# A change to a kernel

A Trainium2 kernel in raw Bass. Each change is traced through the code before it is run; then its result is given, and at the end why.

## The inputs

The reference program's inputs, by name, type and shape:

~~~text
x: float32 [32, 32, 512]
ctx_768: float32 [32, 257, 384]
mask_BxS2_bf1: bool [32, 257]
L0_xattn_Wq: float32 [512, 512]
L0_xattn_Wk: float32 [384, 512]
L0_xattn_Wv: float32 [384, 512]
L0_xattn_Wo: float32 [512, 512]
L0_attn_Wq: float32 [512, 512]
L0_attn_Wk: float32 [512, 512]
L0_attn_Wv: float32 [512, 512]
L0_attn_Wo: float32 [512, 512]
L0_attn_bo: float32 [512]
L0_ffn_n1_w: float32 [512]
L0_ffn_qkv_w: float32 [1536, 512]
L0_ffn_o_w: float32 [512, 512]
L0_ffn_n2_w: float32 [512]
L0_ffn_gate_w: float32 [8, 512]
L0_ffn_up_w: float32 [2048, 512]
L0_ffn_down_w: float32 [512, 2048]
~~~

## The kernel

This version passes the check below. Parts that the changes do not touch are left out, as marked.

~~~python
from contextlib import ExitStack
import concourse.bass as bass
from concourse import mybir
F32 = mybir.dt.float32
F32R = mybir.dt.float32r
U8 = mybir.dt.uint8
ALU = mybir.AluOpType
ACT = mybir.ActivationFunctionType
AX = mybir.AxisListType
P = 128
D = 512
KC = D // P
CC = 3
HD = 32
SEQ = 32
NB = 32
KEYS = 257
MAIN = KEYS - 1
PAIRS = NB // 2
TILES = NB * SEQ // P
HALVES = 2
HT = TILES // HALVES
HALF = HT * P
HPAIRS = PAIRS // HALVES
# ... lines 25 to 31 left out
UNITS = ["x_wo", "a_v", "a_k", "a_q", "a_wo", "f_v", "f_k", "f_q", "f_wo",
         "up0", "up1", "down0", "down1", "up2", "up3", "down2", "down3"]
NU = len(UNITS)
RING = 3
# ... lines 36 to 39 left out
USES = 52 // 2
FREES = 36 // 2
class Chain:
    def __init__(self, eng, sem):
        self.eng, self.sem, self.base, self.n = eng, sem, 0, 0
    def step(self, ins):
        ins.then_inc(self.sem, 1)
        self.n += 1
    def wait(self):
        self.eng.wait_ge(self.sem, self.base + self.n)
    def enter(self, i, per):
        self.before, self.per = self.base + self.n, per
# ... lines 52 to 55 left out
def wait(eng, sem, value):
    if not isinstance(value, int) or value > 0:
        eng.wait_ge(sem, value)
def stand_alone(eng, passed):
    eng.sem_inc(passed, 1)
def product(pe, out, left, right, first, last):
# ... lines 62 to 67 stand in the diff
    with ExitStack() as stack:
        banks = {}
# ... lines 70 to 80 stand in the diff
        def sb(name, shape, dt=F32):
            return stack.enter_context(nc.sbuf_tensor(name, shape, dt))
        def sem(name):
            return stack.enter_context(nc.semaphore(name))
        def split_pair(name, shape):
            return sb(name + "_hi", shape, F32R), sb(name + "_lo", shape, F32R)
        proj = [banks["proj0"], banks["proj1"]]
# ... lines 88 to 94 stand in the diff
        k_last = sb("k_last", [P, KC, NB])
        v_last = sb("v_last", [NB, 4, 4, HD])
        v_last_all = sb("v_last_all", [P, NB, P])
        ctx_raw = [sb(f"ctx_raw{i}", [P, CC, 512]) for i in range(2)]
        ctx_s = [split_pair(f"ctx{i}", [P, CC, 512]) for i in range(2)]
# ... lines 100 to 122 left out
        passed_pool, passed_dve, passed_sp = sem("passed_pool"), sem("passed_dve"), sem("passed_sp")
        w_in = [sem(f"w_in{i}") for i in range(3)]
        w_hi, w_lo = sem("w_hi"), sem("w_lo")
# ... lines 126 to 131 left out
        x_in = sem("x_in")
# ... lines 133 to 146 left out
        heads_out = [sem(f"heads_out{i}") for i in range(2)]
        block = stack.enter_context(nc.Block())
        @block.sync
        def _(sp):
# ... lines 151 to 159 left out
            def store_heads(t, par):
                q = 2 * t + par
                sp.wait_ge(heads_ready, q + 1)
                stand_alone(sp, passed_sp)
                sp.dma_start(heads_dram[bass.ds(q, 1)].rearrange("o p n -> (o p) n"), heads_t[par][:]
                             ).then_inc(heads_out[par], 16)
            sp.dma_start(last_raw[:], ctx_last).then_inc(last_in, 16)
            sp.dma_start(wk_raw[:], wk).then_inc(w_in[0], 16)
            load_pair(0, 0)
            sp.dma_start(x_raw[:], x_tiles[0]).then_inc(x_in, 16)
            sp.dma_start(wv_raw[:], wv).then_inc(w_in[1], 16)
            sp.dma_start(wq_raw[:], wq).then_inc(w_in[2], 16)
# ... lines 172 to 174 left out
            sp.wait_ge(last_v_done, 1)
            sp.dma_start(vlast_dram.rearrange("b a n -> b (a n)"),
                         v_last[:].rearrange("b a g d -> b (a g d)")).then_inc(vlast_out, 16)
            sp.wait_ge(vlast_out, 16)
            for a in range(4):
# ... lines 180 to 185 stand in the diff
                sp.dma_start(x_raw[:], x_tiles[bass.ds(t + 1, 1)].rearrange("o p d -> (o p) d")
                             ).then_inc(x_in, 16)
                for par in range(2):
                    sp.wait_ge(ctx_ready, 2 * t + par + 1)
                    stand_alone(sp, passed_sp)
                    load_pair(t + 1, par)
                    sp.wait_ge(mask_ready, 2 * t + par + 1)
# ... lines 193 to 198 stand in the diff
                sp.wait_ge(heads_out[par], 16 * TILES)
        @block.gpsimd
        def _(pool):
            chain = Chain(pool, pool_step)
            def split_ctx(t, par):
                q = 2 * t + par
                wait(pool, s_read, 8 * q - 6)
# ... lines 206 to 209 left out
                wait(pool, v_full[1], 2 * q - 2)
                pool.wait_ge(ctx_in[par], 16 * t + 16)
                hi, lo = ctx_s[par]
                stand_alone(pool, passed_pool)
                chain.step(pool.tensor_scalar(hi[:], ctx_raw[par][:], 1.0, None, ALU.mult))
                chain.wait()
                pool.tensor_tensor(lo[:], ctx_raw[par][:], hi[:].bitcast(F32), ALU.subtract
                                   ).then_inc(ctx_ready, 1)
            def root(t):
# ... lines 219 to 221 left out
                chain.wait()
# ... lines 223 to 227 left out
            chain.wait()
# ... lines 229 to 242 left out
        def _(act):
            def copy_k(t, par, j):
                q = 2 * t + par
                act.wait_ge(k_full[0], 2 * q + j + 1)
                act.activation(k_t[par][:, 2 * j, :, 0:MAIN],
                               proj[0][:].rearrange("p (b n) -> p b n", b=2), ACT.Copy).then_inc(k_done[0], 1)
            def copy_v(t, par, j):
                q = 2 * t + par
                act.wait_ge(v_full[0], 2 * q + j + 1)
                act.activation(v_sb[par][:, j, 0, :], proj[0][:], ACT.Copy).then_inc(v_done[0], 1)
# ... lines 253 to 265 left out
            def copy_xt(t):
                act.wait_ge(xt_full, t + 1)
                act.activation(x_t[0][:].rearrange("p c n -> p (c n)"), tr[0][:], ACT.Copy).then_inc(xt_hi, 1)
# ... lines 269 to 275 left out
            for n, (raw, parts) in enumerate(((wk_raw, wk_s), (wv_raw, wv_s), (wq_raw, wq_s))):
                act.wait_ge(w_in[n], 16)
                act.activation(parts[0][:], raw[:], ACT.Copy).then_inc(w_hi, 1)
                if n == 0:
                    act.wait_ge(last_in, 16)
                    act.wait_ge(last_zero, 2)
                    act.activation(last_s[0][:, :, 0:NB], last_raw[:], ACT.Copy).then_inc(w_hi, 1)
# ... lines 283 to 319 left out
        def _(dve):
# ... lines 321 to 352 left out
            def norm_stats(t):
                dve.wait_ge(x_in, 16 * t + 16)
                chain.step(dve.bn_stats(stats[:], x_raw[:]))
                chain.wait()
# ... lines 357 to 377 left out
            def finish_heads(t, par):
                q = 2 * t + par
                dve.wait_ge(exp_done, 2 * q + 2)
                chain.step(dve.reciprocal(r_denom[:], denom[:].rearrange("p b g -> p (b g)")))
                chain.step(dve.tensor_tensor(
                    last_part[:], probs[:, :, :, MAIN].rearrange("p b g -> p (b g)").unsqueeze(2).to_broadcast([P, 8, HD]),
                    v_last_all[:, bass.ds(2 * q, 2), :].rearrange("p b (g d) -> p (b g) d", g=4), ALU.mult))
                chain.wait()
                dve.wait_ge(pv_full, 2 * q + 2)
                for b in range(2):
                    for a in range(4):
                        rows = slice(32 * a, 32 * a + 32)
                        part = dve.tensor_tensor(
                            heads[rows, 4 * b:4 * b + 4, :],
                            out_bank[b][rows, :].rearrange("p (g n) -> p g n", g=4)[:, :, rows],
                            last_part[rows, 4 * b:4 * b + 4, :], ALU.add)
                part.then_inc(pv_read, 1)
                dve.wait_ge(pv_read, q + 1)
                chain.step(dve.tensor_tensor(heads[:], heads[:], r_denom[:].unsqueeze(2).to_broadcast([P, 8, HD]), ALU.mult))
                chain.wait()
                wait(dve, heads_out[par], 16 * t)
                dve.transpose(heads_t[par][:], heads[:].rearrange("p n d -> p (n d)")).then_inc(heads_ready, 1)
# ... lines 400 to 402 left out
            for n, (raw, parts) in enumerate(((wk_raw, wk_s), (last_raw, last_s), (wv_raw, wv_s), (wq_raw, wq_s))):
                dve.wait_ge(w_hi, n + 1)
                cols = NB if n == 1 else D
                dve.tensor_tensor(parts[1][:, :, 0:cols], raw[:], parts[0][:, :, 0:cols].bitcast(F32), ALU.subtract
                                  ).then_inc(w_lo, 1)
# ... lines 408 to 424 left out
            def even_pair(t, more):
# ... lines 426 to 431 left out
                copy_pt(t, 0, 0)
                copy_pt(t, 0, 1)
# ... lines 434 to 441 stand in the diff
                even_pair(t, True)
                mask_max(t, 1)
# ... lines 444 to 447 left out
                last_key(t + 1, 0)
                copy_q(t + 1)
# ... lines 450 to 457 stand in the diff
            copy_pt(TILES - 1, 1, 0)
            copy_pt(TILES - 1, 1, 1)
            finish_heads(TILES - 1, 1)
        @block.tensor
        def _(pe):
            def keys(t, par, js):
                q = 2 * t + par
                pe.wait_ge(ctx_ready, q + 1)
                for j in js:
                    for bank in range(2):
                        g = 2 * j + bank
                        if j == 0:
                            wait(pe, v_done[bank], 2 * q)
                        else:
                            pe.wait_ge(k_done[bank], 2 * q + 1)
                        for c in range(CC):
# ... lines 474 to 482 stand in the diff
                        else:
                            pe.wait_ge(v_done[bank], 2 * q + 1)
                        at = slice(MAIN * b + P * bank, MAIN * b + P * bank + P)
                        for c in range(CC):
                            last = product(pe, proj[bank][:], [s[:, c, at] for s in ctx_s[par]],
                                           [w[:, c, :] for w in wv_s], c == 0, c == CC - 1)
                        last.then_inc(v_full[bank], 1)
# ... lines 490 to 500 left out
            def transpose_x(t):
                pe.wait_ge(x_hat_ready, t + 1)
                wait(pe, pt_done[0], 4 * t - 2)
# ... lines 504 to 506 left out
            def queries(t):
                pe.wait_ge(xt_lo, t + 1)
                wait(pe, pt_done[1], 4 * t - 2)
# ... lines 510 to 518 left out
            def transpose_probs(t, par):
                q = 2 * t + par
                for b in range(2):
                    pe.wait_ge(exp_done, 2 * q + b + 1)
                    for c in range(2):
                        wait(pe, pt_done[c], 2 * q + b)
# ... lines 525 to 527 left out
            def attend(t, par):
# ... lines 529 to 531 left out
                wait(pe, pv_read, q)
# ... lines 533 to 541 left out
            pe.wait_ge(w_lo, 2)
# ... lines 543 to 547 left out
            pe.wait_ge(w_lo, 3)
# ... lines 549 to 556 left out
            pe.wait_ge(w_lo, 4)
# ... lines 558 to 560 left out
            values(0, 0)
            def even_pair(t):
# ... lines 563 to 570 stand in the diff
                transpose_x(t + 1)
                keys(t + 1, 0, (0,))
                queries(t + 1)
                keys(t + 1, 0, (1,))
# ... lines 575 to 590 stand in the diff
        def sem(name):
            return stack.enter_context(nc.semaphore(name))
        def split_pair(name, shape):
            return sb(name + "_hi", shape, F32R), sb(name + "_lo", shape, F32R)
        proj = [banks["proj0"], banks["proj1"]]
        tr = [banks["tr0"], banks["tr1"]]
        score_bank = [banks["s0"], banks["s1"]]
# ... lines 598 to 609 stand in the diff
        v_tok = sb("v_tok", [P, HT, D])
        masked = sb("masked", [P, 16, SEQ])
        pr = sb("pr", [P, 16, SEQ])
        pt_diag = [sb(f"pt_diag{i}", [P, 16, P]) for i in range(2)]
        causal = sb("causal", [P, SEQ])
        act_buf = [sb(f"act_buf{i}", [P, HALF]) for i in range(2)]
# ... lines 616 to 629 left out
        top = sb("top", [P, HT, NE])
        g_small = sb("g_small", [P, 5, HT])
        weight = sb("weight", [P, HT])
# ... lines 633 to 642 stand in the diff
        t_full = [sem(f"t_full{i}") for i in range(2)]
        t_hi, x_hat_ready = sem("t_hi"), sem("c_x_hat_ready")
        t_free = [sem(f"t_free{i}") for i in range(2)]
        heads_hi, heads_lo = sem("heads_hi"), sem("heads_lo")
# ... lines 647 to 654 left out
        down_full, down_read, final, stored = sem("down_full"), sem("down_read"), sem("final"), sem("stored")
        def proj_full(n, h):
            return p_full[n % 2], USES * h + n // 2 + 1
# ... lines 658 to 707 stand in the diff
                stand_alone(pool, passed_pool)
                chain.step(pool.tensor_scalar(root_in[:, 0, t:t + 1], mean_var[:, t, 1:2], LN_EPS, None, ALU.add))
                chain.wait()
                pool.tensor_tensor(rstd[:, 0, t:t + 1], root_in[:, 0, t:t + 1], minus_half[:], ALU.pow
                                   ).then_inc(rstd_ready, 1)
            def root_square(h, stage, t):
                pool.wait_ge(square_ready, 8 * h + 4 * (stage - 1) + t + 1)
                stand_alone(pool, passed_pool)
                chain.step(pool.tensor_scalar(root_in[:, 1, t:t + 1], square_sum[:, t:t + 1], 1.0 / D, RMS_EPS,
                                              ALU.mult, ALU.add))
                chain.wait()
                pool.tensor_tensor(rstd[:, 1, t:t + 1], root_in[:, 1, t:t + 1], minus_half[:], ALU.pow
                                   ).then_inc(rms_ready, 1)
# ... lines 721 to 747 stand in the diff
                root_var(h, 1, 2)
                root_square(h, 1, 1)
                root_var(h, 1, 3)
# ... lines 751 to 764 stand in the diff
                act.activation(xt_s[0][:, :, t * P:(t + 1) * P],
                               tr[n % 2][:].rearrange("p (c n) -> p c n", c=KC), ACT.Copy).then_inc(t_hi, 1)
            def copy_v(h, layer, t):
                n = USE_V[layer] + t
                act.wait_ge(*proj_full(n, h))
                act.activation(v_tok[:, t, :], proj[n % 2][:], ACT.Copy).then_inc(p_free[n % 2], 1)
            def copy_kq(h, layer, m):
# ... lines 772 to 779 left out
                act.activation(q_t[m % 2][:], proj[1][:], ACT.Copy).then_inc(p_free[1], 1)
# ... lines 781 to 783 left out
            def high_heads(h, layer, m):
                n = 4 * layer + m
                act.wait_ge(at_full[n % 2], 4 * h + n // 2 + 1)
                act.activation(heads_s[0][:, m, :], out_bank[n % 2][:], ACT.Copy).then_inc(heads_hi, 1)
            def square(h, stage, t):
# ... lines 789 to 792 left out
                act.wait_ge(square_ready, 8 * h + 4 * (stage - 1) + t)
                act.activation(act_buf[0][:], y[:, t, :], ACT.Square, accum_out=square_sum[:, t:t + 1]
                               ).then_inc(square_ready, 1)
            def attention(h, layer):
                for m in range(KC):
                    copy_kq(h, layer, m)
                    if m >= 1:
# ... lines 800 to 830 stand in the diff
                copy_v(h, 1, 1)
# ... lines 832 to 837 stand in the diff
                high_xt(h, 2, 0)
                square(h, 2, 2)
                high_xt(h, 2, 1)
                square(h, 2, 3)
                high_xt(h, 2, 2)
# ... lines 843 to 848 stand in the diff
                            n = USE_UP[f] + j
                            act.wait_ge(*proj_full(n, h))
# ... lines 851 to 854 left out
                        if j:
                            act.wait_ge(silu_ready, 16 * h + 8 * f + j)
                            act.activation(h_s[0][:, j - 1, :], act_buf[(j - 1) % 2][:], ACT.Copy, scale=0.5
                                           ).then_inc(h_hi, 1)
# ... lines 859 to 869 stand in the diff
            def low_xt(h, stage, t):
                n = 4 * stage + t
                at = slice(t * P, (t + 1) * P)
# ... lines 873 to 878 stand in the diff
                dve.tensor_tensor(heads_s[1][:, m, :], out_bank[n % 2][:], heads_s[0][:, m, :].bitcast(F32),
                                  ALU.subtract).then_inc(heads_lo, 1)
            def add_res(h, stage, t):
# ... lines 882 to 887 stand in the diff
                    chain.step(dve.bn_stats(stats[:, t, :], row))
                    chain.wait()
                    stand_alone(dve, passed_dve)
                    dve.bn_aggr(mean_var[:, t, :], stats[:, t, :]).then_inc(var_ready, 1)
            def layer_norm(h, stage, t):
                dve.wait_ge(rstd_ready, 8 * h + 4 * stage + t + 1)
                if stage == 0:
                    dve.tensor_scalar(x_hat[t % 2][:], res[:, t, :], mean_var[:, t, 0:1], rstd[:, 0, t:t + 1],
                                      ALU.subtract, ALU.mult).then_inc(x_hat_ready, 1)
                    chain.step(dve.tensor_tensor(res[:, t, :], res[:, t, :], bo_all[:], ALU.add))
                else:
                    dve.tensor_scalar(y[:, t, :], res[:, t, :], mean_var[:, t, 0:1], rstd[:, 0, t:t + 1],
                                      ALU.subtract, ALU.mult).then_inc(y_ready, 1)
            def rms_norm(h, stage, t):
                dve.wait_ge(rms_ready, 8 * h + 4 * (stage - 1) + t + 1)
# ... lines 903 to 905 left out
            def softmax(h, layer, m):
# ... lines 907 to 909 left out
                if layer == 1:
                    chain.step(dve.tensor_tensor(masked[:], bank, causal[:].unsqueeze(1).to_broadcast([P, 16, SEQ]), ALU.add))
                    chain.wait()
                    bank = masked[:]
                chain.step(dve.tensor_reduce(row_max[:], bank, AX.X, ALU.max))
                chain.wait()
                dve.tensor_tensor(pr[:], bank, row_max[:].unsqueeze(2).to_broadcast([P, 16, SEQ]), ALU.subtract
                                  ).then_inc(shifted, 1)
            def softmax_end(h, layer, m):
# ... lines 919 to 921 left out
                chain.wait()
                if layer == 0:
                    chain.step(dve.tensor_scalar(den[:], den[:], DEN_EPS, None, ALU.add))
                    chain.wait()
                chain.step(dve.reciprocal(r_den[:], den[:]))
                chain.wait()
                chain.step(dve.tensor_tensor(pr[:], pr[:], r_den[:].unsqueeze(2).to_broadcast([P, 16, SEQ]), ALU.mult))
                chain.wait()
# ... lines 930 to 940 left out
            def gate_top(h):
# ... lines 942 to 945 left out
                chain.wait()
                chain.step(dve.tensor_copy(g_small[:, 0, :], top[:, :, 0]))
                chain.wait()
                dve.tensor_tensor(top[:], top[:], g_small[:, 0, :].unsqueeze(2).to_broadcast([P, HT, NE]),
                                  ALU.subtract).then_inc(top_ready, 1)
            def gate_weight(h):
# ... lines 952 to 954 left out
                chain.wait()
                chain.step(dve.reciprocal(g_small[:, 3, :], g_small[:, 1, :]))
                chain.wait()
                chain.step(dve.tensor_tensor(g_small[:, 2, :], g_small[:, 2, :], g_small[:, 3, :], ALU.mult))
                chain.wait()
                chain.step(dve.tensor_scalar(g_small[:, 4, :], g_small[:, 2, :], TOPK_EPS, None, ALU.add))
                chain.wait()
                chain.step(dve.reciprocal(g_small[:, 3, :], g_small[:, 4, :]))
                chain.wait()
                dve.tensor_tensor(weight[:], g_small[:, 2, :], g_small[:, 3, :], ALU.mult).then_inc(weight_ready, 1)
# ... lines 965 to 970 left out
            def low_h(h, f, j):
                k = 8 * f + j
                dve.wait_ge(h_hi, 16 * h + k + 1)
                dve.scalar_tensor_tensor(h_s[1][:, j, :], act_buf[j % 2][:], 0.5, h_s[0][:, j, :].bitcast(F32),
                                         ALU.mult, ALU.subtract).then_inc(h_lo, 1)
            def add_down(h, f, t):
                dve.wait_ge(down_full, 8 * h + 4 * f + t + 1)
                dve.scalar_tensor_tensor(y[:, t, :], down_bank[t][:], weight[:, t:t + 1], y[:, t, :],
                                         ALU.mult, ALU.add).then_inc(down_read, 1)
            dve.wait_ge(const_in, 48)
# ... lines 981 to 999 stand in the diff
                        low_xt(h, 0, t - 2)
# ... lines 1001 to 1010 stand in the diff
                rms_norm(h, 1, 0)
# ... lines 1012 to 1031 left out
                for f in range(2):
# ... lines 1033 to 1040 left out
                    for t in range(HT):
                        add_down(h, f, t)
                        if f == 1:
                            dve.wait_ge(down_read, 8 * h + 4 * f + t + 1)
                            dve.tensor_tensor(y[:, t, :], y[:, t, :], res[:, t, :], ALU.add).then_inc(final, 1)
            chain.leave(HALVES)
        @block.tensor
        def _(pe):
            def project(h, stage, t):
# ... lines 1050 to 1059 stand in the diff
                                   [s[:, c, :] for s in w], c == 0, c == KC - 1)
                last.then_inc(p_full[n % 2], 1)
            def transpose_x(h, stage, t):
                n = 4 * stage + t
# ... lines 1064 to 1068 left out
            def values(h, layer, t):
                n = USE_V[layer] + t
                u = (1, 5)[layer]
                if t == 0:
                    pe.wait_ge(unit_ready, 2 * NU * h + 2 * u + 2)
                pe.wait_ge(t_free[t % 2], 6 * h + (4 * layer + t) // 2 + 1)
                pe.wait_ge(*proj_free(n, h))
                for c in range(KC):
                    last = product(pe, proj[n % 2][:], [s[:, c, t * P:(t + 1) * P] for s in xt_s],
                                   [s[:, c, :] for s in unit_s[u % RING]], c == 0, c == KC - 1)
                last.then_inc(p_full[n % 2], 1)
            def features(h, u, n, m):
                if m == 0:
                    pe.wait_ge(unit_ready, 2 * NU * h + 2 * u + 2)
# ... lines 1083 to 1090 left out
                last.then_inc(p_full[n % 2], 1)
# ... lines 1092 to 1095 left out
            def scores(h, layer, m):
# ... lines 1097 to 1104 left out
                for t in range(HT):
                    for b in range(4):
                        rows = slice(32 * b, 32 * b + 32)
                        last = pe.matmul(score_bank[n % 2][rows, t * P:(t + 1) * P],
                                         q_t[m % 2][:, t * P + 32 * b:t * P + 32 * b + 32],
                                         k_diag[m % 2][:, 4 * t + b, :], start=True, stop=True)
                last.then_inc(sc_full[n % 2], 1)
            def attend(h, layer, m):
                n = 4 * layer + m
                pe.wait_ge(pt_ready, 8 * h + n + 1)
# ... lines 1115 to 1121 stand in the diff
                        last = pe.matmul(out_bank[n % 2][rows, t * P:(t + 1) * P],
                                         v_tok[:, t, m * P + 32 * a:m * P + 32 * a + 32],
                                         pt_diag[m % 2][:, 4 * t + a, :], start=True, stop=True)
# ... lines 1125 to 1153 left out
            def down(h, f):
                for d in range(2):
                    u = (11, 15)[f] + d
                    pe.wait_ge(unit_ready, 2 * NU * h + 2 * u + 2)
                    pe.wait_ge(h_lo, 16 * h + 8 * f + 4 * d + 4)
                    for t in range(HT):
                        if d == 0 and f == 0:
# ... lines 1161 to 1167 stand in the diff
                            last = product(pe, down_bank[t][:], [s[:, 4 * d + c, t * P:(t + 1) * P] for s in h_s],
                                           [s[:, c, :] for s in unit_s[u % RING]],
                                           d == 0 and c == 0, d == 1 and c == KC - 1)
                        if d == 1:
                            last.then_inc(down_full, 1)
                        elif t == HT - 1:
                            last.then_inc(down_half, 1)
            pe.wait_ge(gate_ready, 2)
# ... lines 1176 to 1253 left out
~~~

## The check

Each version is built for the chip and then run in the instruction-level simulator with its race detector on. The run must end, and the outputs must be finite and agree with the reference within bounds. A version can fail by a data race, a semaphore race, a deadlock, NaN or inf, wrong values, a read of memory that it has not written, or a refusal by the build. The simulator fills memory that was never written with NaN and refuses most reads of bytes that still belong to an earlier tile.

## Change 1, to the kernel above

~~~diff
--- before.py
+++ after.py
@@ -62,6 +62,16 @@
     pe.matmul(out, left[0], right[0], start=first, stop=False)
     pe.matmul(out, left[0], right[1], start=False, stop=False)
     return pe.matmul(out, left[1], right[0], start=False, stop=last)
+class Shared:
+    def __init__(self, nc, stack):
+        self.raw = stack.enter_context(nc.sbuf_tensor("raw", [P, KC, D], F32))
+        self.heads_raw = stack.enter_context(nc.sbuf_tensor("heads_raw", [P, KC, HALF], F32R))
+        self.unit_in = [stack.enter_context(nc.semaphore(f"unit_in{i}")) for i in range(2)]
+        self.heads_in = stack.enter_context(nc.semaphore("c_heads_in"))
+def load_heads(sp, shared, heads_dram, h):
+    sp.dma_start(shared.heads_raw[:].bitcast(F32).rearrange("p t d -> p (t d)").rearrange("p (q n) -> p q n", q=HPAIRS),
+                 heads_dram.rearrange("(h q) p n -> h p q n", h=HALVES)[bass.ds(h, 1)]
+                 .rearrange("o p q n -> (o p) q n")).then_inc(shared.heads_in, 16)
 def build(nc, x, ctx_main, ctx_last, mask, wq, wk, wv, units, gate, n1, n2, bo, out):
     heads_dram = nc.dram_tensor("heads_scratch", (PAIRS, P, 256), F32, kind="Internal").ap()
     vlast_dram = nc.dram_tensor("vlast_scratch", (NB, 4, P), F32, kind="Internal").ap()
@@ -70,11 +80,12 @@
         for name in ("proj0", "proj1", "tr0", "tr1", "s0", "s1", "o0", "o1"):
             banks[name] = stack.enter_context(nc.psum_tensor(name, [P, 512], F32))
         ident = stack.enter_context(nc.sbuf_tensor("ident", [P, P], F32))
-        cross_attention(nc, banks, ident, x, ctx_main, ctx_last, mask, wq, wk, wv,
-                        heads_dram, vlast_dram)
-        rest_of_layer(nc, banks, ident, x, heads_dram, units, gate, n1, n2, bo, out)
-def cross_attention(nc, banks, ident, x, ctx_main, ctx_last, mask, wq, wk, wv,
-                    heads_dram, vlast_dram):
+        shared = Shared(nc, stack)
+        cross_attention(nc, banks, ident, shared, x, ctx_main, ctx_last, mask, wq, wk, wv,
+                        heads_dram, vlast_dram, units)
+        rest_of_layer(nc, banks, ident, shared, x, heads_dram, units, gate, n1, n2, bo, out)
+def cross_attention(nc, banks, ident, shared, x, ctx_main, ctx_last, mask, wq, wk, wv,
+                    heads_dram, vlast_dram, units):
     x_tiles = x.rearrange("(t p) d -> t p d", p=P)
     mask_pairs = mask.rearrange("(q b) j -> q b j", b=2)
     with ExitStack() as stack:
@@ -88,7 +99,7 @@
         tr = [banks["tr0"], banks["tr1"]]
         score_bank = [banks["s0"], banks["s1"]]
         out_bank = [banks["o0"], banks["o1"]]
-        wk_raw, wv_raw, wq_raw = sb("wk_raw", [P, CC, D]), sb("wv_raw", [P, CC, D]), sb("wq_raw", [P, KC, D])
+        wk_raw, wv_raw, wq_raw = sb("wk_raw", [P, CC, D]), sb("wv_raw", [P, CC, D]), shared.raw
         wk_s, wv_s, wq_s = split_pair("wk", [P, CC, D]), split_pair("wv", [P, CC, D]), split_pair("wq", [P, KC, D])
         last_raw = sb("ctx_last_raw", [P, CC, NB])
         last_s = split_pair("ctx_last", [P, CC, P])
@@ -180,6 +191,10 @@
                 sp.dma_start(v_last_all[32 * a:32 * a + 32],
                              vlast_dram[:, a, :].unsqueeze(0).to_broadcast([SEQ, NB, P])
                              ).then_inc(vlast_in, 16)
+            sp.wait_ge(w_lo, 4)
+            for v in range(2):
+                sp.dma_start(shared.raw[:, 2 * v:2 * v + 2, :], units[0, :, 2 * v:2 * v + 2, :]
+                             ).then_inc(shared.unit_in[v], 16)
             with sp.Fori(0, TILES - 1) as t:
                 sp.wait_ge(x_hat_ready, t + 1)
                 stand_alone(sp, passed_sp)
@@ -193,6 +208,9 @@
                     stand_alone(sp, passed_sp)
                     load_mask(t + 1, par)
                     store_heads(t, par)
+            for par in range(2):
+                sp.wait_ge(heads_out[par], 16 * TILES // HALVES)
+            load_heads(sp, shared, heads_dram, 0)
             for par in range(2):
                 store_heads(TILES - 1, par)
             for par in range(2):
@@ -434,8 +452,8 @@
                 if more:
                     norm_apply(t + 1)
                 copy_v(t, 1, 0)
+                finish_heads(t, 0)
                 copy_v(t, 1, 1)
-                finish_heads(t, 0)
             chain.enter(0, 7)
             with dve.Fori(0, TILES - 1) as t:
                 chain.base = chain.before + 7 * t
@@ -450,8 +468,8 @@
                 copy_pt(t, 1, 0)
                 copy_pt(t, 1, 1)
                 copy_v(t + 1, 0, 0)
+                finish_heads(t, 1)
                 copy_v(t + 1, 0, 1)
-                finish_heads(t, 1)
             chain.leave(TILES - 1)
             even_pair(TILES - 1, False)
             mask_max(TILES - 1, 1)
@@ -474,9 +492,9 @@
                             last = product(pe, proj[bank][:], [w[:, c, g * P:(g + 1) * P] for w in wk_s],
                                            [s[:, c, :] for s in ctx_s[par]], c == 0, c == CC - 1)
                         last.then_inc(k_full[bank], 1)
-            def values(t, par):
-                q = 2 * t + par
-                for b in range(2):
+            def values(t, par, bs=(0, 1)):
+                q = 2 * t + par
+                for b in bs:
                     for bank in range(2):
                         if b == 0:
                             pe.wait_ge(k_done[bank], 2 * q + 2)
@@ -563,8 +581,9 @@
                 scores(t, 0)
                 keys(t, 1, (0, 1))
                 transpose_probs(t, 0)
-                values(t, 1)
+                values(t, 1, (0,))
                 attend(t, 0)
+                values(t, 1, (1,))
             with pe.Fori(0, TILES - 1) as t:
                 even_pair(t)
                 scores(t, 1)
@@ -575,16 +594,16 @@
                 transpose_q(t + 1)
                 pe.wait_ge(q_diag_ready, 2 * t + 4)
                 transpose_probs(t, 1)
-                values(t + 1, 0)
+                values(t + 1, 0, (0,))
                 attend(t, 1)
+                values(t + 1, 0, (1,))
             even_pair(TILES - 1)
             scores(TILES - 1, 1)
             transpose_probs(TILES - 1, 1)
             attend(TILES - 1, 1)
-def rest_of_layer(nc, banks, ident, x, heads_dram, units, gate, n1, n2, bo, out):
+def rest_of_layer(nc, banks, ident, shared, x, heads_dram, units, gate, n1, n2, bo, out):
     x_halves = x.rearrange("(h t p) d -> h p t d", h=HALVES, p=P)
     out_halves = out.rearrange("(h t p) d -> h p t d", h=HALVES, p=P)
-    heads_halves = heads_dram.rearrange("(h q) p n -> h p q n", h=HALVES)
     with ExitStack() as stack:
         def sb(name, shape, dt=F32):
             return stack.enter_context(nc.sbuf_tensor(name, shape, dt))
@@ -598,12 +617,12 @@
         out_bank = [banks["o0"], banks["o1"]]
         down_bank = score_bank + out_bank
         gate_bank, gate_t_bank = score_bank
-        unit_raw = [sb(f"unit_raw{i}", [P, 2, D]) for i in range(2)]
+        unit_raw = [shared.raw[:, 2 * i:2 * i + 2, :] for i in range(2)]
         unit_s = [split_pair(f"unit{i}", [P, KC, D]) for i in range(RING)]
         res = sb("res", [P, HT, D])
         y = sb("y", [P, HT, D])
         heads_s = split_pair("heads_s", [P, KC, HALF])
-        xt_s = split_pair("xt_s", [P, KC, HALF])
+        xt_s = sb("xt_s_hi", [P, KC, HALF], F32R), shared.heads_raw
         x_hat = [sb(f"c_x_hat{i}", [P, D]) for i in range(2)]
         q_t = [sb(f"q_t{i}", [P, HALF]) for i in range(2)]
         k_diag = [sb(f"k_diag{i}", [P, 16, P]) for i in range(2)]
@@ -633,10 +652,10 @@
         passed_pool, passed_dve, passed_pe = sem("c_passed_pool"), sem("c_passed_dve"), sem("c_passed_pe")
         passed_sp = sem("c_passed_sp")
         const_in, gate_in = sem("const_in"), sem("gate_in")
-        const_ready, gate_ready = sem("const_ready"), sem("gate_ready")
-        unit_in = [sem(f"unit_in{i}") for i in range(2)]
-        unit_ready, down_half = sem("unit_ready"), sem("down_half")
-        x_in, heads_in = sem("c_x_in"), sem("c_heads_in")
+        const_ready, kdiag_ready, gate_ready = sem("const_ready"), sem("kdiag_ready"), sem("gate_ready")
+        unit_in, heads_in = shared.unit_in, shared.heads_in
+        unit_hi, unit_ready, down_half = sem("unit_hi"), sem("unit_ready"), sem("down_half")
+        x_in = [sem(f"c_x_in{i}") for i in range(HT)]
         pool_step, dve_step = sem("c_pool_step"), sem("c_dve_step")
         p_full = [sem(f"p_full{i}") for i in range(2)]
         p_free = [sem(f"p_free{i}") for i in range(2)]
@@ -658,50 +677,61 @@
         def proj_free(n, h):
             return p_free[n % 2], FREES * h + n // 2
         def unit_used(u, h):
+            if u < 0:
+                return ((down_half, 2 * h), (down_full, 8 * h), (p_full[1], USES * h))[u + RING]
             last_use = {0: 3, 1: 7, 2: 14, 3: 15, 4: 19, 5: 23, 6: 30, 7: 31, 8: 35, 9: 39, 10: 43, 13: 47, 14: 51}
             if u in last_use:
                 return proj_full(last_use[u], h)
             if u in (11, 15):
                 return down_half, 2 * h + (1 if u == 11 else 2)
             return down_full, 8 * h + (4 if u == 12 else 8)
+        heads_raw = shared.heads_raw[:].bitcast(F32).rearrange("p t d -> p (t d)")
         block = stack.enter_context(nc.Block())
         @block.sync
         def _(sp):
             def load_unit(h, u):
                 for v in range(2):
-                    wait(sp, unit_ready, 2 * NU * h + (2 * u + v - 1 if u else 0))
-                    sp.dma_start(unit_raw[v][:], units[u, :, 2 * v:2 * v + 2, :]).then_inc(unit_in[v], 16)
+                    wait(sp, unit_ready, 2 * (NU * h + u) + v - 1)
+                    sp.dma_start(unit_raw[v], units[u, :, 2 * v:2 * v + 2, :]).then_inc(unit_in[v], 16)
+            def half(h):
+                for u in range(1, NU):
+                    load_unit(h, u)
+            def store(h, t):
+                sp.wait_ge(final, 4 * h + t + 1)
+                stand_alone(sp, passed_sp)
+                sp.dma_start(out_halves[bass.ds(h, 1), :, t, :].rearrange("o p d -> (o p) d"), y[:, t, :]
+                             ).then_inc(stored, 16)
+            def load_x(h, t):
+                sp.dma_start(res[:, t, :], x_halves[bass.ds(h, 1), :, t, :].rearrange("o p d -> (o p) d")
+                             ).then_inc(x_in[t], 16)
+            for t in range(HT):
+                load_x(0, t)
             sp.dma_start(gate_raw[:], gate).then_inc(gate_in, 16)
             for row, vector in ((n1_all, n1), (n2_all, n2), (bo_all, bo)):
                 sp.dma_start(row[:], vector.unsqueeze(0).to_broadcast([P, D])).then_inc(const_in, 16)
-            with sp.Fori(0, HALVES) as h:
-                load_unit(h, 0)
-                sp.wait_ge(stored, 64 * h)
+            with sp.Fori(0, HALVES - 1) as h:
+                half(h)
+                load_unit(h + 1, 0)
+                sp.wait_ge(p_full[1], USES * (h + 1))
                 stand_alone(sp, passed_sp)
-                sp.dma_start(y[:].rearrange("p t d -> p (t d)").rearrange("p (q n) -> p q n", q=HPAIRS),
-                             heads_halves[bass.ds(h, 1)].rearrange("o p q n -> (o p) q n")).then_inc(heads_in, 16)
-                sp.wait_ge(final, 4 * h)
-                stand_alone(sp, passed_sp)
-                sp.dma_start(res[:], x_halves[bass.ds(h, 1)].rearrange("o p t d -> (o p) t d")).then_inc(x_in, 16)
-                for u in range(1, NU):
-                    load_unit(h, u)
+                load_heads(sp, shared, heads_dram, h + 1)
+                for t in range(HT):
+                    store(h, t)
+                    load_x(h + 1, t)
+            half(HALVES - 1)
+            for t in range(HT):
+                store(HALVES - 1, t)
+            sp.wait_ge(stored, 16 * HT * HALVES)
         @block.gpsimd
         def _(pool):
             chain = Chain(pool, pool_step)
-            def split_unit(h, u):
+            def low_unit(h, u):
                 hi, lo = unit_s[u % RING]
-                if u >= RING:
-                    used, count = unit_used(u - RING, h)
-                else:
-                    used, count = ((down_half, 2 * h), (down_full, 8 * h), (p_full[1], USES * h))[u]
-                pool.wait_ge(used, count)
                 for v in range(2):
-                    pool.wait_ge(unit_in[v], 16 * (NU * h + u + 1))
+                    pool.wait_ge(unit_hi, 2 * (NU * h + u) + v + 1)
                     stand_alone(pool, passed_pool)
                     at = slice(2 * v, 2 * v + 2)
-                    chain.step(pool.tensor_scalar(hi[:, at, :], unit_raw[v][:], 1.0, None, ALU.mult))
-                    chain.wait()
-                    pool.tensor_tensor(lo[:, at, :], unit_raw[v][:], hi[:, at, :].bitcast(F32), ALU.subtract
+                    pool.tensor_tensor(lo[:, at, :], unit_raw[v], hi[:, at, :].bitcast(F32), ALU.subtract
                                        ).then_inc(unit_ready, 1)
             def root_var(h, stage, t):
                 pool.wait_ge(var_ready, 8 * h + 4 * stage + t + 1)
@@ -721,27 +751,26 @@
             chain.step(pool.memset(minus_half[:], -0.5))
             for part in gate_s:
                 pool.memset(part[:].bitcast(F32), 0.0).then_inc(const_ready, 1)
-            for i in range(2):
-                pool.memset(k_diag[i][:], 0.0).then_inc(const_ready, 1)
             chain.step(pool.memset(causal[:], 0.0))
             chain.wait()
             for b in range(4):
                 rows = slice(32 * b, 32 * b + 32)
                 pool.affine_select(out=causal[rows, :], in_=causal[rows, :], compare_op=ALU.is_ge, fill=-BIG,
                                    base=0, pattern=[[-1, SEQ]], channel_multiplier=1).then_inc(const_ready, 1)
-                pool.wait_ge(const_ready, 5 + b)
-            for i in range(2):
-                pool.memset(pt_diag[i][:], 0.0).then_inc(const_ready, 1)
-            per = 2 * NU + 16
+                pool.wait_ge(const_ready, 3 + b)
+            per = 16
             chain.enter(0, per)
             with pool.Fori(0, HALVES) as h:
                 chain.base = chain.before + per * h
-                split_unit(h, 0)
-                split_unit(h, 1)
-                for t in range(HT):
-                    root_var(h, 0, t)
-                for u in range(2, 6):
-                    split_unit(h, u)
+                low_unit(h, 0)
+                low_unit(h, 1)
+                root_var(h, 0, 0)
+                root_var(h, 0, 1)
+                low_unit(h, 2)
+                root_var(h, 0, 2)
+                root_var(h, 0, 3)
+                for u in range(3, 6):
+                    low_unit(h, u)
                 root_var(h, 1, 0)
                 root_var(h, 1, 1)
                 root_square(h, 1, 0)
@@ -751,14 +780,20 @@
                 root_square(h, 1, 2)
                 root_square(h, 1, 3)
                 for u in range(6, 10):
-                    split_unit(h, u)
+                    low_unit(h, u)
                 for t in range(HT):
                     root_square(h, 2, t)
                 for u in range(10, NU):
-                    split_unit(h, u)
+                    low_unit(h, u)
             chain.leave(HALVES)
         @block.scalar
         def _(act):
+            def high_unit(h, u):
+                act.wait_ge(*unit_used(u - RING, h))
+                for v in range(2):
+                    act.wait_ge(unit_in[v], 16 * (NU * h + u + 1))
+                    act.activation(unit_s[u % RING][0][:, 2 * v:2 * v + 2, :], unit_raw[v], ACT.Copy
+                                   ).then_inc(unit_hi, 1)
             def high_xt(h, stage, t):
                 n = 4 * stage + t
                 act.wait_ge(t_full[n % 2], 6 * h + n // 2 + 1)
@@ -800,31 +835,40 @@
                         exp(h, layer, m - 1)
                     if m >= 2:
                         high_heads(h, layer, m - 2)
+                high_unit(h, (5, 9)[layer])
                 exp(h, layer, 3)
                 high_heads(h, layer, 2)
                 high_heads(h, layer, 3)
+                high_unit(h, (6, 10)[layer])
             act.wait_ge(gate_in, 16)
             act.wait_ge(const_ready, 2)
             act.activation(gate_s[0][:, :, 0:NE], gate_raw[:], ACT.Copy).then_inc(gate_ready, 1)
-            act.wait_ge(const_ready, 4)
             with act.Fori(0, HALVES) as h:
+                high_unit(h, 0)
                 act.wait_ge(heads_in, 16 * h + 16)
                 act.activation(heads_s[0][:].rearrange("p g (n i) -> p g n i", i=SEQ),
-                               y[:].rearrange("p t d -> p (t d)").rearrange("p (n g i) -> p g n i", g=4, i=SEQ),
+                               heads_raw.rearrange("p (n g i) -> p g n i", g=4, i=SEQ),
                                ACT.Copy).then_inc(heads_hi, 1)
-                for t in (0, 1, 2):
-                    high_xt(h, 0, t)
+                high_unit(h, 1)
+                high_xt(h, 0, 0)
+                high_xt(h, 0, 1)
+                high_unit(h, 2)
+                high_xt(h, 0, 2)
                 copy_v(h, 0, 0)
+                high_unit(h, 3)
                 copy_v(h, 0, 1)
                 high_xt(h, 0, 3)
                 copy_v(h, 0, 2)
                 copy_v(h, 0, 3)
+                high_unit(h, 4)
+                act.wait_ge(kdiag_ready, 2)
                 attention(h, 0)
                 square(h, 1, 0)
                 square(h, 1, 1)
                 high_xt(h, 1, 0)
                 square(h, 1, 2)
                 high_xt(h, 1, 1)
+                high_unit(h, 7)
                 copy_v(h, 1, 0)
                 square(h, 1, 3)
                 high_xt(h, 1, 2)
@@ -832,6 +876,7 @@
                 high_xt(h, 1, 3)
                 copy_v(h, 1, 2)
                 copy_v(h, 1, 3)
+                high_unit(h, 8)
                 attention(h, 1)
                 square(h, 2, 0)
                 square(h, 2, 1)
@@ -843,6 +888,7 @@
                 high_xt(h, 2, 3)
                 act.wait_ge(gate_full, h + 1)
                 act.activation(logits[:], gate_bank[0:NE, :], ACT.Copy).then_inc(logits_ready, 1)
+                high_unit(h, 11)
                 for f in range(2):
                     for j in range(9):
                         if j < 8:
@@ -859,11 +905,11 @@
                         if f == 0 and j == 2:
                             act.wait_ge(top_ready, h + 1)
                             act.activation(top[:], top[:], ACT.Exp).then_inc(top_exp, 1)
-                for t in range(HT):
-                    act.wait_ge(final, 4 * h + t + 1)
-                    act.dma_start(out_halves[bass.ds(h, 1), :, t, :].rearrange("o p d -> (o p) d"), y[:, t, :]
-                                  ).then_inc(stored, 16)
-            act.wait_ge(stored, 64 * HALVES)
+                        if j == 4:
+                            high_unit(h, (12, 16)[f])
+                    if f == 0:
+                        for u in (13, 14, 15):
+                            high_unit(h, u)
         @block.vector
         def _(dve):
             chain = Chain(dve, dve_step)
@@ -873,6 +919,13 @@
                 dve.wait_ge(t_hi, 12 * h + n + 1)
                 dve.tensor_tensor(xt_s[1][:, :, at], tr[n % 2][:].rearrange("p (c n) -> p c n", c=KC),
                                   xt_s[0][:, :, at].bitcast(F32), ALU.subtract).then_inc(t_free[n % 2], 1)
+            def low_raw_heads(h, t):
+                dve.wait_ge(heads_hi, 9 * h + 1)
+                at = slice(t * P, (t + 1) * P)
+                dve.tensor_tensor(heads_s[1][:, :, at].rearrange("p g (n i) -> p g n i", i=SEQ),
+                                  heads_raw.rearrange("p (n g i) -> p g n i", g=4, i=SEQ)[:, :, 4 * t:4 * t + 4],
+                                  heads_s[0][:, :, at].rearrange("p g (n i) -> p g n i", i=SEQ).bitcast(F32),
+                                  ALU.subtract).then_inc(heads_lo, 1)
             def low_heads(h, layer, m):
                 n = 4 * layer + m
                 dve.wait_ge(heads_hi, 9 * h + 1 + n + 1)
@@ -882,6 +935,8 @@
                 n = USE_WO[stage] + t
                 row = y[:, t, :] if stage == 2 else res[:, t, :]
                 dve.wait_ge(*proj_full(n, h))
+                if stage == 0:
+                    dve.wait_ge(x_in[t], 16 * h + 16)
                 dve.tensor_tensor(row, proj[n % 2][:], row, ALU.add).then_inc(p_free[n % 2], 1)
                 if stage < 2:
                     dve.wait_ge(p_free[n % 2], FREES * h + n // 2 + 1)
@@ -981,19 +1036,19 @@
             dve.wait_ge(gate_ready, 1)
             dve.tensor_tensor(gate_s[1][:, :, 0:NE], gate_raw[:], gate_s[0][:, :, 0:NE].bitcast(F32), ALU.subtract
                               ).then_inc(gate_ready, 1)
-            dve.wait_ge(const_ready, 10)
+            for i in range(2):
+                dve.memset(k_diag[i][:], 0.0).then_inc(kdiag_ready, 1)
+                chain.step(dve.memset(pt_diag[i][:], 0.0))
             per = 63
             chain.enter(0, per)
             with dve.Fori(0, HALVES) as h:
                 chain.base = chain.before + per * h
-                dve.wait_ge(heads_hi, 9 * h + 1)
-                dve.tensor_tensor(heads_s[1][:].rearrange("p g (n i) -> p g n i", i=SEQ),
-                                  y[:].rearrange("p t d -> p (t d)").rearrange("p (n g i) -> p g n i", g=4, i=SEQ),
-                                  heads_s[0][:].rearrange("p g (n i) -> p g n i", i=SEQ).bitcast(F32),
-                                  ALU.subtract).then_inc(heads_lo, 1)
-                dve.wait_ge(x_in, 16 * h + 16)
+                low_raw_heads(h, 0)
+                low_raw_heads(h, 1)
                 for t in range(HT):
                     add_res(h, 0, t)
+                    if t < 2:
+                        low_raw_heads(h, t + 2)
                     if t >= 1:
                         layer_norm(h, 0, t - 1)
                     if t >= 2:
@@ -1001,10 +1056,12 @@
                 layer_norm(h, 0, 3)
                 low_xt(h, 0, 2)
                 low_xt(h, 0, 3)
+                dve.wait_ge(const_ready, 6)
                 attention(h, 0)
                 chain.wait()
                 add_res(h, 1, 0)
                 add_res(h, 1, 1)
+                dve.wait_ge(stored, 16 * HT * h)
                 layer_norm(h, 1, 0)
                 add_res(h, 1, 2)
                 layer_norm(h, 1, 1)
@@ -1050,10 +1107,13 @@
                 n = USE_WO[stage] + t
                 w = unit_s[(0, 4, 8)[stage] % RING]
                 if t == 0:
-                    pe.wait_ge(heads_lo, 9 * h + (1, 5, 9)[stage])
+                    if stage:
+                        pe.wait_ge(heads_lo, 12 * h + (8, 12)[stage - 1])
                     pe.wait_ge(unit_ready, 2 * NU * h + 2 * (0, 4, 8)[stage] + 2)
                     if stage == 0:
                         pe.wait_ge(silu_ready, 16 * h)
+                if stage == 0:
+                    pe.wait_ge(heads_lo, 12 * h + t + 1)
                 pe.wait_ge(*proj_free(n, h))
                 for c in range(KC):
                     last = product(pe, proj[n % 2][:], [s[:, c, t * P:(t + 1) * P] for s in heads_s],
@@ -1115,7 +1175,7 @@
                 if n < 2:
                     pe.wait_ge(down_read, 8 * h)
                 else:
-                    pe.wait_ge(heads_lo, 9 * h + n)
+                    pe.wait_ge(heads_lo, 12 * h + HT + n - 1)
                 for t in range(HT):
                     for a in range(4):
                         rows = slice(32 * a, 32 * a + 32)
@@ -1161,7 +1221,7 @@
                             if t < 2:
                                 pe.wait_ge(top_ready, h + 1)
                             else:
-                                pe.wait_ge(heads_lo, 9 * h + 9)
+                                pe.wait_ge(heads_lo, 12 * h + 12)
                         elif d == 0:
                             pe.wait_ge(down_read, 8 * h + t + 1)
                         for c in range(KC):
~~~

### Trace

1. Hunks in order.
- `Shared`: `raw` (P,4,512 F32), `heads_raw` (F32R), semaphores `unit_in`, `c_heads_in`; `load_heads`.
- `build` and signatures: `shared` and `units` passed on. `wq_raw` becomes `shared.raw`.
- Cross SP: after `w_lo` 4, unit 0 is loaded into `shared.raw`; after the loop, half 0 of `heads_dram` goes into `heads_raw`.
- Cross DVE: `finish_heads` moves ahead of the second `copy_v`. Cross PE: `values` split around `attend`.
- Rest: `unit_raw` and `xt_s[1]` alias the shared tensors; semaphores `kdiag_ready`, `unit_hi`, `x_in[t]`.
- Rest SP: per-tile x loads and stores, heads load for half 1.
- Pool: `split_unit` becomes `low_unit`; `const_ready` total falls to 6; `per = 16`.
- ACT: `high_unit` calls inserted; output DMAs removed.
- DVE: `low_raw_heads`, `x_in` wait, diagonal memsets, `stored` wait.
- PE: `heads_lo` counts go to 12 per half.

2. Does unit 0 overwrite `wq_raw` too early? DVE reads it for n=3 after `w_hi` 4, set by ACT's high copy, and then brings `w_lo` to 4. SP waits for 4. Both readers are finished. The unit 0 DMAs put 16 on each `unit_in[v]`, and `high_unit(0,0)` waits for 16*(0+0+1)=16. Closed.

3. Is half 0 in DRAM before `load_heads`? TILES=8, so the wait is `heads_out[par]` >= 64, four stores of each parity, q=0..7. Could a fifth store in flight fill the count? `wait(dve, heads_out[par], 16 * t)` precedes the transpose that permits store t, so one store per parity is in flight. SP has already passed `heads_ready` 14, which implies at least 96. The last stores write q=14,15, disjoint from 0..7. Half 1 is read after the final `16 * TILES` waits. Closed.

4. Cross reordering, t=0: PE issues values(0,1) b=0, attend(0,0), then b=1. DVE issues `copy_v(t,1,0)`, `finish_heads(t,0)`, `copy_v(t,1,1)`. `finish_heads` waits for `pv_full` 2q+2; attend comes before b=1 on PE, so it does not need the later copy. PE b=1 waits for `v_done[bank]` 2q+1, the b=0 copy. No cycle is visible. Cross space grows by 8 KiB for `heads_raw`, but several allocations are left out, so no total can be formed.

5. `heads_raw` as the low half of `xt_s`: ACT reads it before `heads_hi`, and DVE reads it four times, the last before `layer_norm(h, 0, 0)`. The first `low_xt(h,0,0)` comes at t=2, after `add_res(h,0,2)` has waited on its own `p_free` increment. For half 1, SP waits for `p_full[1]` >= 26; use 51 gives 51//2+1=26, the last use of up3 and so the last read of `xt_s` named in `last_use`. The slice `4 * t:4 * t + 4` gives [P,4,4,32] on both sides. Closed.

6. Counts. `heads_lo`: four raw plus eight low heads = 12. Stage 1 needs 4+4=8, stage 2 needs 12, attend n needs 4+n-1; they agree. `const_ready`: 2 gate memsets plus 4 selects = 6, and pool waits for 3+b. Pool chain: eight `root_var` and eight `root_square` = 16. `kdiag_ready` reaches 2 by DVE memsets before ACT writes `k_diag`. `stored`: 64 per half, waited before the first printed write of `y`.

7. Res reload: `load_x(h+1,t)` follows `final` 4h+t+1, which is the last add reading `res[:, t]`. The next reader waits for `x_in[t]` 32. Closed.

8. Unit pipeline. `unit_raw[v]` is half v of one single unit, so half v of unit u+1 cannot be loaded until half v of unit u is finished: `wait(sp, unit_ready, 2 * (NU * h + u) + v - 1)`. For u=1, v=0 the value is 1, meaning low_unit(0) v=0 is done. ACT now waits inline for `unit_in`, so its place relative to pool's order matters. Can ACT wait for a load that needs a later ACT instruction?

9. Half 0, first calls. high_unit(0) needs the cross load. high_unit(1) needs low_unit(0), first on pool. high_unit(2) needs low_unit(1), second on pool. high_unit(3) needs low_unit(2), behind `root_var(h,0,1)`; that needs `add_res(0,1)`, which needs no later ACT work. high_unit(4) needs low_unit(3), behind root_var(0,2) and (0,3); DVE reaches those with high_xt(0,0) and earlier ACT work. Units 5 and 6 need low_unit 4 and 5, which pool issues in `for u in range(3, 6)`. All close.

10. high_unit(0,7). ACT order printed:
`square(h, 1, 0)`, `square(h, 1, 1)`, `high_xt(h, 1, 0)`, `square(h, 1, 2)`, `high_xt(h, 1, 1)`, `high_unit(h, 7)`, `copy_v(h, 1, 0)`, `square(h, 1, 3)`.
high_unit(7) waits for `unit_in[0]` >= 16*(0+7+1)=128: unit 0 plus units 1..7. Loading unit 7, v=0, waits for `unit_ready` >= 14+0-1=13. low_unit 0..5 give 12. The thirteenth is low_unit(6) v=0.

11. Where is low_unit(6) on pool? Order: `root_var(h, 1, 0)`, `root_var(h, 1, 1)`, `root_square(h, 1, 0)`, `root_var(h, 1, 2)`, `root_square(h, 1, 1)`, `root_var(h, 1, 3)`, `root_square(h, 1, 2)`, `root_square(h, 1, 3)`, then `for u in range(6, 10)`. root_square(0,1,3) waits for `square_ready` >= 0+0+3+1 = 4. The increment sits in ACT's `square`, one per call; three calls precede high_unit(7), so the value is 3. The fourth, `square(h, 1, 3)`, stands behind high_unit(7) on ACT.

12. Can another party break this? `square` itself confirms the numbering: it waits for `square_ready` 8h+4(stage-1)+t before its own increment, so value 4 comes after t=3. The pool waits are explicit instructions in its program, and `low_unit(6)` cannot pass them. The Trainium skill states that each engine has its own instruction stream and synchronizes through semaphores; ACT's stream stops at the wait. SP has no alternative load for unit 7. The cycle is ACT high_unit(7) -> SP load_unit(7) -> pool low_unit(6) -> pool root_square(1,3) -> ACT square(1,3) -> ACT high_unit(7).

13. Was it absent before? `split_unit` did both halves on pool, and ACT never waited for `unit_in`; pool passed root_square(1,3) once ACT ran square(1,3). The edge is new.

14. Remaining places, briefly. high_unit(8) follows square(1,3) and needs low_unit(7), which would be reachable. high_unit(9) and (10) need low_unit 8 and 9, inside the same pool group. high_unit(11) comes after all stage 2 squares. Only unit 7 is misplaced in this way.

15. Weighing. The cross part and the first attention of half 0 run with closed orderings. The cycle in steps 10 to 12 holds on every schedule in the first trip of the half loop. The unseen space total is the only earlier risk. The forecast is a hang.

Verdict before the run: it deadlocks (chance of passing: 3 in 100).

### Result

The version deadlocked.

~~~text
DeadlockException: Deadlock detected!
simulate(): machine quiescent with 8 timeline(s) still parked — deadlock:
  Core 0: PL waits for ACT, ACT waits for SP, SP waits for PL.
  The program has branches, so an instruction said to be still to come may never run.
  Core 0: PL is stuck at I-1977 (EventSemaphore, just before kernel.py:746): square_ready (Sem202) is 3 and must be >= 4. ACT I-2351 (Activation, kernel.py:829) adds 1 on each pass of its loop, and ACT is stuck in that loop at I-2374; 7 more instructions would add to it.
  Core 0: ACT is stuck at I-2374 (Activation, kernel.py:795): unit_in0 (Sem100) is 112 and must be >= 128. SP I-1602 (DMACopy, kernel.py:695) adds 16 on each pass of its loop, and SP is stuck in that loop at I-1626; 32 more instructions would add to it.
  Core 0: SP is stuck at I-1626 (DMACopy, kernel.py:695): unit_ready (Sem172) is 12 and must be >= 13. PL I-1803 (TensorTensor, kernel.py:734) adds 1 on each pass of its loop, and PL is stuck in that loop at I-1977; 33 more instructions would add to it.
  Core 0: DVE is stuck at I-3039 (TensorScalarPtr, kernel.py:958): rms_ready (Sem203) is 3 and must be >= 4. PL I-1943 (TensorTensor, kernel.py:749) adds 1 on each pass of its loop, and PL is stuck in that loop at I-1977; 7 more instructions would add to it.
  Core 0: PE is stuck at I-3949 (EventSemaphore, just before kernel.py:1127): c_x_hat_ready (Sem187) is 7 and must be >= 8. DVE I-2770 (Tensor
~~~

## Trying a fix

Steps 10 to 12 found this cycle. PL holds at `square_ready` 3 of 4, ACT at `unit_in0` 112 of 128 and SP at `unit_ready` 12 of 13. `high_unit(h, 7)` must follow `square(h, 1, 3)`, keeping the early unit load.

~~~diff
--- before.py
+++ after.py
@@ -869,7 +869,7 @@
                 square(h, 1, 2)
                 high_xt(h, 1, 1)
-                high_unit(h, 7)
                 copy_v(h, 1, 0)
                 square(h, 1, 3)
+                high_unit(h, 7)
                 high_xt(h, 1, 2)
                 copy_v(h, 1, 1)
~~~

With `square(h, 1, 3)` first, `square_ready` reaches 4, pool reaches `low_unit(h, 6)`, and SP can load unit 7 before attention 1 needs it. No count or space total changes. The printed waits of units 8 to 16 and of the second half find their producers earlier in ACT's order. The remaining risk is a race or a wait in left-out lines that the hang hid, which weighs less than the closed cycle. Chance of passing: 86 in 100.

The patched version passed the check.

The pass confirms that the cycle is gone and nothing behind it fails the check; the patched version was not run on a chip. The patch cures the fault. It gives up starting unit 7's high copy before `copy_v(h, 1, 0)` and `square(h, 1, 3)`. The "must follow" in the text of the try is too strong: issuing `low_unit(h, 6)` before `root_square(h, 1, 3)` on Pool would also remove an edge, by the printed counts.

## Why change 1 failed

The deciding rule comes from the code's wait counts and from the Trainium skill's overview: each engine has its own instruction stream and synchronises only through semaphores, so a wait also holds back every increment behind it on its engine. Before the change ACT had no wait on a unit load, so `square(h, 1, 3)` could not stand behind one. A chip would hang too: the debugging page of the Trainium skill lists unsatisfiable semaphore waits as a cause of hangs.

The trace in hindsight. The forecast before the run was right, by the right cause; steps 10 to 12 decided it. The stop at unit 7 confirms step 9, since units 0 to 6 were all loaded in half 0, and the unseen space total of step 4 did not stop the build. Steps 4 and 9 rested partly on left-out lines. The later units of step 14 were not reached in the failing run; the patched version ran through them and both halves without another hang, which bears out that step's finding on unit 7.

To carry over. When one engine's split work is shared out to a second engine that waits inline for a load, trace load, buffer release and the releasing engine's program order back to the second engine. Check each inserted call against increments that this engine issues only later.
